# A change to a kernel

A Trainium2 kernel in raw Bass. Each change is traced through the code before it is run; then its result is given, and at the end why.

## The inputs

From the reference program:

~~~python
kernel_name = 'mk_conv_seq_d4_conv_nhwc768_7300a9'
~~~

The reference program's inputs, by name, type and shape:

~~~text
x: float32 [2, 128, 128, 768]
L0_conv_w1: float32 [2, 8, 96, 96]
L0_conv_b1: float32 [2, 8, 96]
L0_conv_w2: float32 [2, 8, 96, 96]
L0_conv_b2: float32 [2, 8, 96]
L1_conv_w1: float32 [2, 8, 96, 96]
L1_conv_b1: float32 [2, 8, 96]
L1_conv_w2: float32 [2, 8, 96, 96]
L1_conv_b2: float32 [2, 8, 96]
L2_conv_w1: float32 [2, 8, 96, 96]
L2_conv_b1: float32 [2, 8, 96]
L2_conv_w2: float32 [2, 8, 96, 96]
L2_conv_b2: float32 [2, 8, 96]
L3_conv_w1: float32 [2, 8, 96, 96]
L3_conv_b1: float32 [2, 8, 96]
L3_conv_w2: float32 [2, 8, 96, 96]
L3_conv_b2: float32 [2, 8, 96]
~~~

## The kernel

This version passes the check below. Lines that stand in the diff are not repeated here, as marked.

~~~python
from contextlib import ExitStack
import numpy as np
import concourse.bass as bass
from concourse import mybir
F32 = mybir.dt.float32
ALU = mybir.AluOpType
ACT = mybir.ActivationFunctionType
P = 128
H = W = 128
KW = W // 2 + 1
HALF = H // 2
NSUM = HALF + 1
CB = 96
NLAYER = 3
LAMBDA = 0.01
ORTHO = float(H * W) ** 0.5
HARTLEY_GAIN = ORTHO / 2
CONST_SHAPES = [("dft_w", 2 * KW), ("dft_h_re", P), ("dft_h_im", P), ("idft_h", P),
                ("idft_w_sum", P), ("idft_w_diff", P), ("identity", CB),
                ("hartley_scale", 1)]
CONST_COLS = sum(n for _, n in CONST_SHAPES)
NCHUNK = HALF // 4 + 1
LOADS = [(0, 16), (112, 16), (16, 16), (96, 16), (32, 32), (64, 32)]
# ... lines 24 to 38 stand in the diff
    if k == 0:
        return [(0, 4, 0), (H - 3, 3, 4)]
    return [(4 * k, 4, 0), (H - 4 * k - 3, 4, 4)]
STORES_BEFORE = [16 * sum(len(chunk_rows(i)) for i in range(k % RING, k, RING)) for k in range(NCHUNK)]
STORES = [16 * sum(len(chunk_rows(i)) for i in range(r, NCHUNK, RING)) for r in range(RING)]
def constants():
    def cos(a):
        return np.cos(2 * np.pi * (a % 128) / 128)
    def sin(a):
        return np.sin(2 * np.pi * (a % 128) / 128)
    n = np.arange(128)
    k65, k63 = np.arange(65), np.arange(1, 64)
    m = {}
    m["dft_w"] = np.hstack([cos(np.outer(n, POS)), -sin(np.outer(n, POS))])
    c_h = cos(np.outer(k65, n))
    c_h[[0, 64]] *= 0.5
    s_h = sin(np.outer(k63, n))
    m["dft_h_re"] = np.vstack([c_h, s_h])
    m["dft_h_im"] = np.vstack([c_h, -s_h])
    m["idft_h"] = np.hstack([cos(np.outer(n, k65)), sin(np.outer(n, k63))])
    edge = cos(np.outer(POS[:2], n))
    c_w, s_w = 2 * cos(np.outer(k63, n)), 2 * sin(np.outer(k63, n))
    m["idft_w_sum"] = np.vstack([edge, c_w, -s_w]) / (H * W)
    m["idft_w_diff"] = np.vstack([-edge, -s_w, -c_w]) / (H * W)
    m["identity"] = np.eye(P, CB)
    m["hartley_scale"] = np.full((P, 1), 1 / ORTHO)
    return np.ascontiguousarray(np.hstack([m[name] for name, _ in CONST_SHAPES]).astype(np.float32))
def layer_scales():
    out = np.zeros((NLAYER, P, 6), np.float32)
# ... lines 68 to 75 stand in the diff
            return ctx.enter_context(nc.sbuf_tensor(name, shape, F32))
        def sem(name):
            return ctx.enter_context(nc.semaphore(name))
        const = sb("const", [P, CONST_COLS])
        mat, at = {}, 0
        for name, cols in CONST_SHAPES:
            mat[name] = const[:, at:at + cols]
            at += cols
        Xt = sb("X", [P, CB * P])
        X = Xt[:, :].rearrange("p (c s) -> p c s", s=P)
        St = sb("S", [P, KW * 2 * P])
        S = St[0:CB, :].rearrange("c (k t s) -> c k t s", t=2, s=P)
        Sflat = St[0:CB, :]
        V = St[:, 0:P * CB].rearrange("p (h c) -> p h c", c=CB)
        Tt = sb("T", [P, KW * 2 * CB])
# ... lines 91 to 112 stand in the diff
        bank = ctx.enter_context(nc.psum_tensor("bank", [P, 8, 512], F32))
# ... lines 114 to 137 stand in the diff
            return bank[0:CB, 4 + j % 4, :]
        def b_cols(j):
            return slice(4 * j * P, min(4 * j + 4, 2 * KW) * P)
        def t_bank(j):
            return bank[:, j % 4, 0:4 * CB]
        def c_bank(j):
# ... lines 144 to 149 stand in the diff
        def take_turn(copy, j, e):
            copy(ZT[:, :, 4 * j:4 * j + 4].rearrange("p c s -> p s c"),
                 t_bank(j).rearrange("p (s c) -> p s c", c=CB)).then_inc(t_taken[e], 1)
# ... lines 153 to 158 stand in the diff
            def load(g, image, chan):
                h0, n = LOADS[g]
                src = x[bass.ds(image, 1), h0:h0 + n, :, bass.ds(chan, CB)]
                sp.dma_start(landing[:, h0:h0 + n, :],
                             src.rearrange("a h w c -> w (a h) c")).then_inc(rows_loaded[g], 16)
            for g in range(len(LOADS)):
                load(g, 0, 0)
            sp.dma_start(const[:, :], consts).then_inc(const_loaded, 16)
            with sp.Fori(0, n_unit) as u:
                image, chan = sp.snap(u % n_img), sp.snap((u // n_img) * CB)
                following = sp.snap((u + 1) % n_unit)
                image1, chan1 = sp.snap(following % n_img), sp.snap((following // n_img) * CB)
                sp.wait_ge(b_done, u * N_B + N_B)
                for g in range(len(LOADS)):
                    load(g, image1, chan1)
                for k in range(NCHUNK):
                    sp.wait_ge(rows_ready, u * NCHUNK + (k + 2))
                    for h0, n, at in chunk_rows(k):
                        dst = out[bass.ds(image, 1), h0:h0 + n, :, bass.ds(chan, CB)]
                        sp.dma_start(dst.rearrange("a h w c -> w (a h) c"),
                                     rows_out[k % RING][:, at:at + n, :]).then_inc(stored[k % RING], 16)
            for r in range(RING):
# ... lines 181 to 254 stand in the diff
            def forward(u):
                pe.wait_ge(x_ready, (u + 1) * NCHUNK)
                for j in range(N_A):
                    if j >= 4:
                        pe.wait_ge(a_taken, u * N_A + (j - 3))
                    for i in range(3):
                        last = mm(a_bank(j)[:, i * 2 * KW:(i + 1) * 2 * KW], X[:, 3 * j + i, :], mat["dft_w"],
                                  start=True, stop=True)
                    last.then_inc(a_done, 1)
                    if j == 1:
                        pe.wait_ge(rows_ready, u * NCHUNK + 1)
                pe.wait_ge(a_taken, u * N_A + N_A)
                for j in range(N_B):
                    if j >= 4:
                        pe.wait_ge(b_taken[j % 2], u * len(range(j % 2, N_B, 2)) + ((j - 4) // 2 + 1))
                    for q in range(4 * j, min(4 * j + 4, 2 * KW)):
                        i = q - 4 * j
# ... lines 272 to 292 stand in the diff
                        o = t_bank(j)[:, i * CB:(i + 1) * CB]
                        pos, part = (s, 0) if s < KW else (s - KW + 2, 1)
                        last = mm(o, S[:, pos, part, :], mat["identity"][0:CB, :], start=True, stop=s >= 2)
                        if s < 2:
                            last = mm(o, S[:, pos, 1, :], mat["identity"][0:CB, :], start=False, stop=True)
                    last.then_inc(t_done, 1)
                for e in range(2):
                    pe.wait_ge(t_taken[e], (u + 1) * (N_T // 2))
                for j in range(N_C):
                    if j >= 4:
                        pe.wait_ge(c_taken[j % 2], u * (N_C // 2) + ((j - 4) // 2 + 1))
                    for i in range(4):
                        last = mm(c_bank(j)[:, i * P:(i + 1) * P], ZT[:, 4 * j + i, :], mat["idft_h"],
                                  start=True, stop=True)
                    last.then_inc(c_done, 1)
                for e in range(2):
                    pe.wait_ge(c_taken[e], (u + 1) * (N_C // 2))
                for k in range(NCHUNK):
                    if k >= 3:
                        pe.wait_ge(rows_ready, u * NCHUNK + (k - 1))
                    even, odds = d_banks(k)
                    h0, n = 4 * k, min(4, NSUM - 4 * k)
                    s = 1 if n == 1 or k == 0 else 0
                    if n > s:
                        mm(odds[:, s * CB:n * CB], mat["idft_w_diff"], V[:, HALF + h0 + s:HALF + h0 + n, :],
                           start=True, stop=True)
                    mm(even[:, 0:n * CB], mat["idft_w_sum"], V[:, h0:h0 + n, :], start=True,
                       stop=True).then_inc(d_done, 1)
# ... lines 321 to 381 stand in the diff
                    take_turn(copy, j, 0)
                for j in range(0, N_C, 2):
                    act.wait_ge(c_done, u * N_C + (j + 1))
                    take_c(copy, j, 0)
                for k in range(NCHUNK - 1):
                    act.wait_ge(d_done, u * NCHUNK + (k + 1))
                    if k >= 2:
                        act.wait_ge(rows_ready, u * NCHUNK + k)
                    s = 1 if k == 0 else 0
                    copy(odd[k % 2][:, s:4, :], d_banks(k)[1][:, s * CB:4 * CB].rearrange("p (h c) -> p h c", c=CB)).then_inc(odd_ready, 1)
        @block.vector
# ... lines 393 to 414 stand in the diff
                dve.wait_ge(edge_step, e0 + 1)
                for t in range(parts):
                    last = dve.scalar_tensor_tensor(edge[:, t], y[t], lo, edge[:, t], ALU.min, ALU.add)
# ... lines 418 to 458 stand in the diff
                    take_turn(dve.tensor_copy, j, 1)
                for j in range(1, N_C, 2):
                    dve.wait_ge(c_done, u * N_C + (j + 1))
                    take_c(dve.tensor_copy, j, 1)
                for k in range(NCHUNK):
                    if k < NCHUNK - 1:
                        dve.wait_ge(odd_ready, u * (NCHUNK - 1) + (k + 1))
                    else:
                        dve.wait_ge(d_done, u * NCHUNK + NCHUNK)
                    dve.wait_ge(stored[k % RING], u * STORES[k % RING] + (1 + STORES_BEFORE[k]))
                    n = min(4, NSUM - 4 * k)
                    s = 1 if n == 1 or k == 0 else 0
                    even = d_banks(k)[0][:, 0:n * CB].rearrange("p (h c) -> p h c", c=CB)
                    o = rows_out[k % RING]
                    if s:
                        last = dve.tensor_copy(o[:, 0, :], even[:, 0, :])
                    if n > s:
                        dve.tensor_tensor(o[:, s:n, :], even[:, s:n, :], odd[k % 2][:, s:n, :], ALU.add)
                        last = dve.tensor_tensor(o[:, 4:4 + n - s, :][:, ::-1, :], even[:, s:n, :], odd[k % 2][:, s:n, :],
                                                 ALU.subtract)
                    last.then_inc(rows_ready, 1)
def build(nc, arrays, shape):
    ins = {}
# ... lines 482 to 488 stand in the diff
    w1 = np.stack([ws[f"L{n}_conv_w1"] for n in range(NLAYER)])
# ... lines 490 to 503 stand in the diff
        "hb1": c(ws["L3_conv_b1"][0][:, :, None]),
        "consts": constants(),
    }
def kernel(**inputs):
    import concourse.bacc as _bacc
    from concourse.bass_utils import run_bass_kernel_spmd as _run
    ws = {k: np.asarray(v) for k, v in inputs.items() if k != "x"}
    arrays = lay_out(np.asarray(inputs["x"]), ws)
    nc = _bacc.Bacc("TRN2", target_bir_lowering=False, num_devices=1)
    build(nc, arrays, arrays["x"].shape)
    r = _run(nc, [arrays], core_ids=[0])
    return r.results[0]["out"]
~~~

## The check

Each version is built for the chip and then run in the instruction-level simulator with its race detector on. The run must end, and the outputs must be finite and agree with the reference within bounds. A version can fail by a data race, a semaphore race, a deadlock, NaN or inf, wrong values, a read of memory that it has not written, or a refusal by the build. The simulator fills memory that was never written with NaN and refuses most reads of bytes that still belong to an earlier tile. The race detector takes semaphore waits and drains, with what follows from them, as order. Queue order serves between TensorE's matmuls and transposes, except in the row-tile case below; on another engine it does not order a compute instruction's write after an earlier compute instruction's read, whatever the distance. It also counts as data races, when nothing orders them, two engines on one PSUM bank and 32-partition quadrant, reads included; two matmuls from different row tiles of one tiling mode into one bank and quadrant; and two Pool instructions in which different Q7 cores both read or both write the same 16 partitions, the cores being counted from each operand's start partition. A wait on an engine's compute instruction covers its earlier compute instructions. Most reads of SBUF or PSUM bytes last written under another tensor's name are refused, padding included.

## Change 1, to the kernel above

~~~diff
--- before.py
+++ after.py
@@ -24,15 +24,27 @@
 LOAD_OF = [1] * 4 + [3] * 4 + [5] * 9
 N_A = CB // 3
 N_B = -(-2 * KW // 4)
-GROUPS = [(0, 2)] + [(p, min(4, KW - p)) for p in range(2, KW, 4)]
+GROUPS = [(p, min(4, KW - p)) for p in range(2, KW, 4)]
+EDGES = len(GROUPS) // 2
+GROUPS[EDGES:EDGES] = [GROUPS.pop(), (0, 2)]
+EDGES = GROUPS.index((0, 2))
 N_G = len(GROUPS)
+N_COMPLEX = NLAYER * N_G
+N_STEP = (NLAYER + 1) * N_G
 N_T = P // 4
 N_C = CB // 4
 POS = np.array([0, HALF] + list(range(1, HALF)))
-RING = 3
-HIN_RING = 3
+RING = 5
+COMB_RING = 3
 def group_of(position):
-    return max(g for g, (p, n) in enumerate(GROUPS) if p <= position)
+    return next(g for g, (p, n) in enumerate(GROUPS) if p <= position < p + n)
+def product(s, t=0):
+    return 3 * min(s, N_COMPLEX) + max(0, s - N_COMPLEX) + t
+def step_before(s, t):
+    n = product(s, t) - 4
+    return None if n < 0 else next(b for b in range(s, -1, -1) if product(b) <= n)
+def b_groups(position, e):
+    return len(range(e, position // 2 + 1, 2))
 def chunk_rows(k):
     if k == NCHUNK - 1:
         return [(HALF, 1, 0)]
@@ -68,8 +80,9 @@
     for layer in range(NLAYER):
         f, g = (1 / ORTHO, ORTHO) if layer == 0 else (1.0, 1.0)
         out[layer] = [f, -f, g, -g, LAMBDA * g, -LAMBDA * g]
+        out[layer, CB, 3] = g
     return out
-def spectral_layers(nc, x, w1, w2, b1, scales, hw1, hw2, hb1, consts, out, n_img, n_blk):
+def spectral_layers(nc, x, w1, w2, b1, b2, scales, hw1, hw2, hb1, consts, out, n_img, n_blk):
     n_unit = n_img * n_blk
     with ExitStack() as ctx:
         def sb(name, shape):
@@ -91,22 +104,28 @@
         T = Tt[:, :].rearrange("p (k t c) -> p k t c", t=2, c=CB)
         ZT = Tt[:, 0:CB * P].rearrange("p (c s) -> p c s", s=P)
         landing = Tt[:, 0:H * CB].rearrange("p (h c) -> p h c", c=CB)
-        O1 = [sb(f"O1_{i}", [CB + 1, 2, 4 * P]) for i in range(2)]
-        hin = [sb(f"hin{i}", [CB, 4 * P]) for i in range(HIN_RING)]
+        O1 = [sb(f"O1_{i}", [CB + 1, 3, 4 * P]) for i in range(2)]
+        comb = [sb(f"comb{i}", [CB, 4 * P]) for i in range(COMB_RING)]
         edge = sb("edge", [CB, 2, 2, P])
-        odd = [sb(f"odd{i}", [P, 4, CB]) for i in range(2)]
-        rows_out = [sb(f"rows_out{i}", [P, 8, CB]) for i in range(RING)]
+        scratch = sb("scratch", [P, 24 * P])
+        odd = [scratch[:, 4 * i * CB:4 * (i + 1) * CB].rearrange("p (h c) -> p h c", c=CB) for i in range(2)]
+        rows_out = [St[:, (P + 8 * i) * CB:(P + 8 * i + 8) * CB].rearrange("p (h c) -> p h c", c=CB) for i in range(RING)]
+        mix_shared, mlp_shared = [[scratch[0:CB, (2 * m + i) * 4 * P:(2 * m + i + 1) * 4 * P] for i in range(2)]
+                                  for m in range(2)]
+        Y = scratch[0:CB, 16 * P:24 * P].rearrange("c (t k) -> c t k", t=2)
         w1_in = sb("w1_in", [CB, 2, CB])
-        w2_in = sb("w2_in", [CB + 1, 2, CB])
+        w2_in = sb("w2_in", [CB, 2, CB])
         b1_in = sb("b1_in", [CB, 2])
         scale_in = sb("scale_in", [P, 6])
         hw1_in = sb("hw1_in", [CB, CB])
         hw2_in = sb("hw2_in", [CB + 1, CB])
         hb1_in = sb("hb1_in", [CB, 1])
-        M1 = sb("M1", [CB, 2, 2, CB])
-        M2 = sb("M2", [CB + 1, 2, 2, CB])
-        bias1 = sb("bias1", [CB, 2])
-        lam = sb("lam", [P, 2])
+        M1 = [sb(f"M1_{i}", [CB, 3, CB]) for i in range(2)]
+        M2 = [sb(f"M2_{i}", [CB + 1, 3, CB]) for i in range(2)]
+        M1_next = sb("M1_next", [CB, 3, CB])
+        M2_next = sb("M2_next", [CB + 1, 3, CB])
+        bias1 = [sb(f"bias1_{i}", [CB, 2]) for i in range(2)]
+        lam = [sb(f"lam{i}", [P, 2]) for i in range(2)]
         HM1 = sb("HM1", [CB, CB])
         HM2 = sb("HM2", [CB + 1, CB])
         hbias1 = sb("hbias1", [CB, 1])
@@ -114,24 +133,30 @@
         const_loaded = sem("const_loaded")
         rows_loaded = [sem(f"rows_loaded{g}") for g in range(len(LOADS))]
         weights_loaded, hweights_loaded = sem("weights_loaded"), sem("hweights_loaded")
-        w1_ready, w2_ready, hw_ready = sem("w1_ready"), sem("w2_ready"), sem("hw_ready")
+        w_ready, hw_ready = sem("w_ready"), sem("hw_ready")
         ones_set = sem("ones_set")
         x_ready = sem("x_ready")
         a_done, a_lower, a_taken = sem("a_done"), sem("a_lower"), sem("a_taken")
         b_done, b_taken = sem("b_done"), [sem("b_taken_act"), sem("b_taken_dve")]
         t_done, t_taken = sem("t_done"), [sem("t_taken_act"), sem("t_taken_dve")]
         c_done, c_taken = sem("c_done"), [sem("c_taken_act"), sem("c_taken_dve")]
-        hin_ready = sem("hin_ready")
+        comb_ready = sem("comb_ready")
+        mix_shared_done, mix_shared_ready = sem("mix_shared_done"), sem("mix_shared_ready")
+        mlp_shared_done, mlp_shared_ready = sem("mlp_shared_done"), sem("mlp_shared_ready")
+        mix_taken, relu_done, y_ready = sem("mix_taken"), sem("relu_done"), sem("y_ready")
+        next_ready = sem("next_ready")
         mix_done, o1_ready = sem("mix_done"), sem("o1_ready")
         mlp_done, z_upper = sem("mlp_done"), sem("z_upper")
         s_updated = sem("s_updated")
         edge_step = sem("edge_step")
         d_done, odd_ready, rows_ready = sem("d_done"), sem("odd_ready"), sem("rows_ready")
         stored = [sem(f"stored{r}") for r in range(RING)]
-        def mix_banks(i):
-            return [bank[0:CB, 2 * (i % 2) + t, :] for t in range(2)]
-        def mlp_banks(i):
-            return [bank[0:CB, 4 + 2 * (i % 2) + t, :] for t in range(2)]
+        def mix_bank(s, t=0):
+            return bank[0:CB, product(s, t) % 4, 0:GROUPS[s % N_G][1] * P]
+        def mlp_bank(s, t=0):
+            return bank[0:CB, 4 + product(s, t) % 4, 0:GROUPS[s % N_G][1] * P]
+        def columns(s):
+            return slice(0, GROUPS[s % N_G][1] * P)
         def a_bank(j):
             return bank[:, j % 4, 0:3 * 2 * KW]
         def b_bank(j):
@@ -144,6 +169,10 @@
             return bank[:, 4 + j % 4, :]
         def d_banks(k):
             return [bank[:, (4, 6, 2)[k % 3] + t, :] for t in range(2)]
+        def wait_for_stores(eng, u, j):
+            if b_cols(j).stop > P * CB >= b_cols(j - 2 if j > 1 else j).stop:
+                for ring in range(RING):
+                    eng.wait_ge(stored[ring], u * STORES[ring] + 1)
         def take_b(copy, j, b0, e):
             cols = b_cols(j)
             copy(Sflat[:, cols], b_bank(j)[:, 0:cols.stop - cols.start]).then_inc(b_taken[e], 1)
@@ -153,6 +182,23 @@
         def take_c(copy, j, e):
             copy(V[:, :, 4 * j:4 * j + 4].rearrange("p h c -> p c h"),
                  c_bank(j).rearrange("p (c h) -> p c h", h=P)).then_inc(c_taken[e], 1)
+        def fold(eng, k, u):
+            if k == LOAD_OF.index(LOAD_OF[k]):
+                for g in (LOAD_OF[k] - 1, LOAD_OF[k]):
+                    eng.wait_ge(rows_loaded[g], (u + 1) * 16)
+            h0, n = 4 * k, min(4, NSUM - 4 * k)
+            if n == 1 or k == 0:
+                a = landing[:, h0, :]
+                ins = eng.tensor_tensor(X[:, :, h0], a, a, ALU.add)
+                if n == 1:
+                    ins.then_inc(x_ready, 1)
+                    return
+                h0, n = 1, 3
+            a = landing[:, h0:h0 + n, :]
+            b = landing[:, H - h0 - n + 1:H - h0 + 1, :][:, ::-1, :]
+            eng.tensor_tensor(X[:, :, h0:h0 + n].rearrange("p c s -> p s c"), a, b, ALU.add)
+            eng.tensor_tensor(X[:, :, HALF + h0:HALF + h0 + n].rearrange("p c s -> p s c"), a, b,
+                               ALU.subtract).then_inc(x_ready, 1)
         block = ctx.enter_context(nc.Block())
         @block.sync
         def _(sp):
@@ -181,74 +227,84 @@
                 sp.wait_ge(stored[r], 1 + n_unit * STORES[r])
         @block.gpsimd
         def _(pool):
-            def fold(k, u):
-                if k == LOAD_OF.index(LOAD_OF[k]):
-                    for g in (LOAD_OF[k] - 1, LOAD_OF[k]):
-                        pool.wait_ge(rows_loaded[g], (u + 1) * 16)
-                h0, n = 4 * k, min(4, NSUM - 4 * k)
-                if n == 1 or k == 0:
-                    a = landing[:, h0, :]
-                    ins = pool.tensor_tensor(X[:, :, h0], a, a, ALU.add)
-                    if n == 1:
-                        ins.then_inc(x_ready, 1)
-                        return
-                    h0, n = 1, 3
-                a = landing[:, h0:h0 + n, :]
-                b = landing[:, H - h0 - n + 1:H - h0 + 1, :][:, ::-1, :]
-                pool.tensor_tensor(X[:, :, h0:h0 + n].rearrange("p c s -> p s c"), a, b, ALU.add)
-                pool.tensor_tensor(X[:, :, HALF + h0:HALF + h0 + n].rearrange("p c s -> p s c"), a, b,
-                                   ALU.subtract).then_inc(x_ready, 1)
-            for k in range(NCHUNK):
-                fold(k, 0)
+            for k in range(0, NCHUNK, 2):
+                fold(pool, k, 0)
+            def combine(u, s):
+                p0, n = GROUPS[s % N_G]
+                if s < N_G:
+                    for e in range(2):
+                        pool.wait_ge(b_taken[e], u * len(range(e, N_B, 2)) + b_groups(p0 + n - 1, e))
+                else:
+                    pool.wait_ge(s_updated, u * N_STEP + (s - N_G + 2))
+                if s >= COMB_RING:
+                    pool.wait_ge(mix_done, u * N_STEP + (s - COMB_RING + 1))
+                pool.tensor_tensor(comb[s % COMB_RING][:, 0:n * P].rearrange("c (k s) -> c k s", s=P),
+                                   S[:, p0:p0 + n, 0, :], S[:, p0:p0 + n, 1, :],
+                                   ALU.add if s < N_COMPLEX else ALU.subtract).then_inc(comb_ready, 1)
+            def load_weights(index, layer):
+                pool.dma_start(w1_in[:, :, :], w1[bass.ds(index, 1)].rearrange("a c t o -> c (a t) o")).then_inc(weights_loaded, 16)
+                pool.dma_start(w2_in[:, :, :], w2[bass.ds(index, 1)].rearrange("a c t o -> c (a t) o")).then_inc(weights_loaded, 16)
+                pool.dma_start(M2_next[CB:CB + 1, 1:3, :], b2[bass.ds(index, 1)]).then_inc(weights_loaded, 16)
+                pool.dma_start(b1_in[:, :], b1[bass.ds(index, 1)].rearrange("a c t -> c (a t)")).then_inc(weights_loaded, 16)
+                pool.dma_start(scale_in[:, :], scales[layer]).then_inc(weights_loaded, 16)
+            def prepare_weights(u, layer):
+                it = u * NLAYER + layer
+                pool.wait_ge(weights_loaded, (it + 1) * 80)
+                for nxt, w in ((M1_next, w1_in), (M2_next, w2_in)):
+                    pool.tensor_tensor(nxt[0:CB, 1, :], w[0:CB, 1, :], w[0:CB, 0, :], ALU.subtract)
+                    pool.tensor_scalar(nxt[0:CB, 0, :], w[0:CB, 0, :], 1.0, None, ALU.mult)
+                    last = pool.tensor_tensor(nxt[0:CB, 2, :], w[0:CB, 0, :], w[0:CB, 1, :], ALU.add)
+                last.then_inc(next_ready, 1)
+                pool.wait_ge(next_ready, it + 1)
+                b = layer % 2
+                if layer:
+                    pool.wait_ge(s_updated, u * N_STEP + (layer - 1) * N_G + 1)
+                scale_weights(M1[b], M1_next, 0)
+                scale_weights(M2[b], M2_next, 2)
+                pool.tensor_copy(bias1[b][:, :], b1_in[:, :])
+                pool.tensor_copy(lam[b][:, :], scale_in[:, 4:6]).then_inc(w_ready, 1)
+                pool.wait_ge(w_ready, it + 1)
+            def scale_weights(m, nxt, column):
+                rows = m.shape[0]
+                pool.tensor_tensor(m[:, 0:2, :].rearrange("c t o -> c (t o)"), nxt[:, 0:2, :].rearrange("c t o -> c (t o)"),
+                                   scale_in[0:rows, column:column + 1].to_broadcast([rows, 2 * CB]), ALU.mult)
+                return pool.tensor_tensor(m[:, 2, :], nxt[:, 2, :],
+                                          scale_in[0:rows, column + 1:column + 2].to_broadcast([rows, CB]), ALU.mult)
             pool.wait_ge(const_loaded, 16)
+            pool.wait_ge(ones_set, 3)
             with pool.Fori(0, n_unit) as u:
                 block_of = pool.snap(u // n_img)
-                for layer in range(NLAYER):
-                    it = u * NLAYER + layer
-                    g0 = (u * (NLAYER + 1) + layer) * N_G
-                    index = pool.snap(layer * n_blk + block_of)
-                    pool.dma_start(w1_in[:, :, :], w1[bass.ds(index, 1)].rearrange("a c t o -> c (a t) o")).then_inc(weights_loaded, 16)
-                    pool.dma_start(w2_in[:, :, :], w2[bass.ds(index, 1)].rearrange("a c t o -> c (a t) o")).then_inc(weights_loaded, 16)
-                    pool.dma_start(b1_in[:, :], b1[bass.ds(index, 1)].rearrange("a c t -> c (a t)")).then_inc(weights_loaded, 16)
-                    pool.dma_start(scale_in[:, :], scales[layer]).then_inc(weights_loaded, 16)
-                    pool.wait_ge(weights_loaded, (it + 1) * 64)
-                    if layer:
-                        pool.wait_ge(mix_done, g0)
-                    f, nf, g, ng = (scale_in[:, n:n + 1] for n in range(4))
-                    pool.tensor_tensor(M1[:, 0, :, :].rearrange("c t o -> c (t o)"), w1_in[:, :, :].rearrange("c t o -> c (t o)"),
-                                       f[0:CB].to_broadcast([CB, 2 * CB]), ALU.mult)
-                    pool.tensor_scalar(M1[:, 1, 0, :], w1_in[:, 1, :], nf[0:CB], None, ALU.mult)
-                    pool.tensor_scalar(M1[:, 1, 1, :], w1_in[:, 0, :], f[0:CB], None, ALU.mult).then_inc(w1_ready, 1)
-                    if layer:
-                        pool.wait_ge(s_updated, g0 + 1)
-                    pool.tensor_tensor(M2[:, 0, :, :].rearrange("c t o -> c (t o)"), w2_in[:, :, :].rearrange("c t o -> c (t o)"),
-                                       g[0:CB + 1].to_broadcast([CB + 1, 2 * CB]), ALU.mult)
-                    pool.tensor_copy(bias1[:, :], b1_in[:, :])
-                    pool.tensor_copy(lam[:, :], scale_in[:, 4:6])
-                    pool.tensor_scalar(M2[0:CB, 1, 0, :], w2_in[0:CB, 1, :], ng[0:CB], None, ALU.mult)
-                    pool.tensor_scalar(M2[0:CB, 1, 1, :], w2_in[0:CB, 0, :], g[0:CB], None, ALU.mult).then_inc(w2_ready, 1)
-                    if layer == 0:
-                        pool.wait_ge(a_done, u * N_A + N_A)
-                    for k in range(layer * NCHUNK // NLAYER, (layer + 1) * NCHUNK // NLAYER):
-                        fold(k, u + 1)
-                    pool.wait_ge(w2_ready, it + 1)
-                pool.dma_start(hw1_in[:, :], hw1[bass.ds(block_of, 1)].rearrange("a c o -> c (a o)")).then_inc(hweights_loaded, 16)
-                pool.dma_start(hw2_in[:, :], hw2[bass.ds(block_of, 1)].rearrange("a c o -> c (a o)")).then_inc(hweights_loaded, 16)
-                pool.dma_start(hb1_in[:, :], hb1[bass.ds(block_of, 1)].rearrange("a c o -> c (a o)")).then_inc(hweights_loaded, 16)
-                pool.wait_ge(hweights_loaded, (u + 1) * 48)
-                pool.tensor_tensor(HM1[:, :], hw1_in[:, :], mat["hartley_scale"][0:CB].to_broadcast([CB, CB]), ALU.mult)
-                pool.tensor_copy(hbias1[:, :], hb1_in[:, :])
-                pool.tensor_scalar(HM2[:, :], hw2_in[:, :], HARTLEY_GAIN, None, ALU.mult).then_inc(hw_ready, 1)
-                g0 = (u * (NLAYER + 1) + NLAYER) * N_G
-                for i, (p0, n) in enumerate(GROUPS):
-                    pool.wait_ge(s_updated, g0 + (i + 2 - N_G))
-                    if i >= HIN_RING:
-                        pool.wait_ge(mix_done, g0 + (i + 1 - HIN_RING))
-                    pool.tensor_tensor(hin[i % HIN_RING][:, 0:n * P].rearrange("c (k s) -> c k s", s=P),
-                                       S[:, p0:p0 + n, 0, :], S[:, p0:p0 + n, 1, :],
-                                       ALU.subtract).then_inc(hin_ready, 1)
+                load_weights(pool.snap(block_of), 0)
+                prepare_weights(u, 0)
+                for ahead in range(2):
+                    combine(u, ahead)
+                for s in range(N_COMPLEX):
+                    layer, i = divmod(s, N_G)
+                    pool.wait_ge(relu_done, u * N_COMPLEX + (s + 1))
+                    o = O1[s % 2]
+                    pool.tensor_tensor(o[0:CB, 2, columns(s)], o[0:CB, 0, columns(s)], o[0:CB, 1, columns(s)],
+                                       ALU.add).then_inc(o1_ready, 1)
+                    combine(u, s + 2)
+                    k = s - N_G
+                    if 0 <= k < NCHUNK:
+                        fold(pool, k, u + 1)
+                    if i == 0 and layer + 1 < NLAYER:
+                        load_weights(pool.snap((layer + 1) * n_blk + block_of), layer + 1)
+                    if i == 0 and layer + 1 == NLAYER:
+                        pool.dma_start(hw1_in[:, :], hw1[bass.ds(block_of, 1)].rearrange("a c o -> c (a o)")).then_inc(hweights_loaded, 16)
+                        pool.dma_start(hw2_in[:, :], hw2[bass.ds(block_of, 1)].rearrange("a c o -> c (a o)")).then_inc(hweights_loaded, 16)
+                        pool.dma_start(hb1_in[:, :], hb1[bass.ds(block_of, 1)].rearrange("a c o -> c (a o)")).then_inc(hweights_loaded, 16)
+                    if i == EDGES and layer + 1 < NLAYER:
+                        prepare_weights(u, layer + 1)
+                    if i == EDGES and layer + 1 == NLAYER:
+                        pool.wait_ge(hweights_loaded, (u + 1) * 48)
+                        pool.tensor_tensor(HM1[:, :], hw1_in[:, :], mat["hartley_scale"][0:CB].to_broadcast([CB, CB]), ALU.mult)
+                        pool.tensor_copy(hbias1[:, :], hb1_in[:, :])
+                        pool.tensor_scalar(HM2[:, :], hw2_in[:, :], HARTLEY_GAIN, None, ALU.mult).then_inc(hw_ready, 1)
+                for s in range(N_COMPLEX + 2, N_STEP):
+                    combine(u, s)
                 pool.wait_ge(hw_ready, u + 1)
-                pool.wait_ge(mlp_done, g0 + N_G)
+                pool.wait_ge(mlp_done, u * N_STEP + N_STEP)
         @block.tensor
         def _(pe):
             mm = pe.matmul
@@ -272,21 +328,57 @@
                         last = mm(b_bank(j)[:, i * P:(i + 1) * P], T[:, q // 2, q % 2, :],
                                   mat[("dft_h_re", "dft_h_im")[q % 2]], start=True, stop=True)
                     last.then_inc(b_done, 1)
-            def layer_groups(g0, mix, mlp, before_mlp):
-                for i in range(N_G + 1):
-                    if i < N_G:
-                        mix(i, *GROUPS[i]).then_inc(mix_done, 1)
-                    if i >= 1:
-                        j = i - 1
-                        if j == 0:
-                            before_mlp()
-                        pe.wait_ge(o1_ready, g0 + (j + 1))
-                        pe.wait_ge(s_updated, g0 + (1 if j < 2 else j))
-                        mlp(j, *GROUPS[j]).then_inc(mlp_done, 1)
-            def inverse(u, s0):
+            def wait_for_bank(u, s, t, waited, complex_taken, taken, taken_base):
+                b = step_before(s, t)
+                if b is None or b in waited:
+                    return
+                waited.add(b)
+                if b < N_COMPLEX:
+                    pe.wait_ge(complex_taken, u * N_COMPLEX + (b + 1))
+                else:
+                    pe.wait_ge(taken, u * N_STEP + (b + 1 + taken_base))
+            def layers(u):
+                mix_waited, mlp_waited = set(), set()
+                for s in range(N_STEP + 1):
+                    if s < N_STEP:
+                        b = s // N_G % 2
+                        if s % N_G == 0:
+                            if s < N_COMPLEX:
+                                pe.wait_ge(w_ready, u * NLAYER + (s // N_G + 1))
+                            else:
+                                pe.wait_ge(hw_ready, u + 1)
+                        pe.wait_ge(comb_ready, u * N_STEP + (s + 1))
+                        v = comb[s % COMB_RING][:, columns(s)]
+                        wait_for_bank(u, s, 0, mix_waited, mix_taken, o1_ready, 0)
+                        if s < N_COMPLEX:
+                            p0, n = GROUPS[s % N_G]
+                            mm(mix_bank(s), M1[b][:, 0, :], v, start=True, stop=True).then_inc(mix_shared_done, 1)
+                            for t in (1, 2):
+                                wait_for_bank(u, s, t, mix_waited, mix_taken, o1_ready, 0)
+                                last = mm(mix_bank(s, t).rearrange("c (k s) -> c k s", s=P), M1[b][:, t, :],
+                                          S[:, p0:p0 + n, t - 1, :], start=True, stop=True)
+                        else:
+                            last = mm(mix_bank(s), HM1[:, :], v, start=True, stop=True)
+                        last.then_inc(mix_done, 1)
+                    if s >= 1:
+                        j = s - 1
+                        b = j // N_G % 2
+                        o1 = O1[j % 2]
+                        pe.wait_ge(o1_ready, u * N_STEP + (j + 1))
+                        wait_for_bank(u, j, 0, mlp_waited, y_ready, s_updated, 1)
+                        if j < N_COMPLEX:
+                            mm(mlp_bank(j), M2[b][0:CB, 0, :], o1[0:CB, 2, columns(j)], start=True,
+                               stop=True).then_inc(mlp_shared_done, 1)
+                            for t in (1, 2):
+                                wait_for_bank(u, j, t, mlp_waited, y_ready, s_updated, 1)
+                                last = mm(mlp_bank(j, t), M2[b][:, t, :], o1[:, t - 1, columns(j)], start=True, stop=True)
+                        else:
+                            last = mm(mlp_bank(j), HM2[:, :], o1[:, 0, columns(j)], start=True, stop=True)
+                        last.then_inc(mlp_done, 1)
+            def inverse(u):
                 for j in range(N_T):
                     slots = range(4 * j, 4 * j + 4)
-                    pe.wait_ge(s_updated, s0 + (2 + max(group_of(s if s < KW else s - KW + 2) for s in slots)))
+                    pe.wait_ge(s_updated, u * N_STEP + (N_COMPLEX + 2 + max(group_of(s if s < KW else s - KW + 2) for s in slots)))
                     if j >= 4:
                         pe.wait_ge(t_taken[j % 2], u * (N_T // 2) + ((j - 4) // 2 + 1))
                     for i, s in enumerate(slots):
@@ -321,61 +413,51 @@
             pe.wait_ge(const_loaded, 16)
             with pe.Fori(0, n_unit) as u:
                 forward(u)
-                with pe.Fori(0, NLAYER) as layer:
-                    it = pe.snap(u * NLAYER + layer + 1)
-                    g0 = pe.snap((u * (NLAYER + 1) + layer) * N_G)
-                    for e in range(2):
-                        pe.wait_ge(b_taken[e], (u + 1) * len(range(e, N_B, 2)))
-                    pe.wait_ge(w1_ready, it)
-                    def mix(i, p0, n):
-                        for t in range(2):
-                            o = mix_banks(i)[t][:, 0:n * P].rearrange("c (k s) -> c k s", s=P)
-                            for part in range(2):
-                                last = mm(o, M1[:, part, t, :], S[:, p0:p0 + n, part, :], start=part == 0, stop=part == 1)
-                        return last
-                    def mlp(i, p0, n):
-                        for t in range(2):
-                            o = mlp_banks(i)[t][:, 0:n * P]
-                            mm(o, M2[:, 0, t, :], O1[i % 2][:, 0, 0:n * P], start=True, stop=False)
-                            last = mm(o, M2[0:CB, 1, t, :], O1[i % 2][0:CB, 1, 0:n * P], start=False, stop=True)
-                        return last
-                    layer_groups(g0, mix, mlp, lambda: pe.wait_ge(w2_ready, it))
-                g0 = pe.snap((u * (NLAYER + 1) + NLAYER) * N_G)
-                pe.wait_ge(hw_ready, u + 1)
-                def hmix(i, p0, n):
-                    pe.wait_ge(hin_ready, u * N_G + (i + 1))
-                    return mm(mix_banks(i)[0][:, 0:n * P], HM1[:, :], hin[i % HIN_RING][:, 0:n * P],
-                              start=True, stop=True)
-                def hmlp(i, p0, n):
-                    return mm(mlp_banks(i)[0][:, 0:n * P], HM2[:, :], O1[i % 2][:, 0, 0:n * P], start=True, stop=True)
-                layer_groups(g0, hmix, hmlp, lambda: None)
-                inverse(u, g0)
+                layers(u)
+                inverse(u)
         @block.scalar
         def _(act):
             def copy(o, i):
                 return act.activation(o, i, ACT.Copy)
-            def relu_groups(g0, parts, bias):
-                for i, (p0, n) in enumerate(GROUPS):
-                    act.wait_ge(mix_done, g0 + (i + 1))
-                    if i >= 2:
-                        act.wait_ge(mlp_done, g0 + (i - 1))
-                    for t in range(parts):
-                        last = act.activation(O1[i % 2][0:CB, t, 0:n * P], mix_banks(i)[t][:, 0:n * P], ACT.Relu,
-                                              bias=bias[:, t:t + 1])
-                    last.then_inc(o1_ready, 1)
+            def layers(u):
+                for s in range(N_COMPLEX + 1):
+                    c = u * N_COMPLEX + s
+                    if s < N_COMPLEX:
+                        act.wait_ge(mix_shared_done, c + 1)
+                        if s >= 2:
+                            act.wait_ge(mix_taken, c - 1)
+                        copy(mix_shared[s % 2][:, columns(s)], mix_bank(s)).then_inc(mix_shared_ready, 1)
+                    if s >= 1:
+                        j = s - 1
+                        act.wait_ge(mlp_shared_done, c)
+                        if j >= 2:
+                            act.wait_ge(y_ready, c - 2)
+                        copy(mlp_shared[j % 2][:, columns(j)], mlp_bank(j)).then_inc(mlp_shared_ready, 1)
+                    if s < N_COMPLEX:
+                        b = s // N_G % 2
+                        if s % N_G == 0:
+                            act.wait_ge(w_ready, u * NLAYER + (s // N_G + 1))
+                        act.wait_ge(mix_taken, c + 1)
+                        for t in range(2):
+                            o = O1[s % 2][0:CB, t, columns(s)]
+                            last = act.activation(o, o, ACT.Relu, bias=bias1[b][:, t:t + 1])
+                        last.then_inc(relu_done, 1)
+                act.wait_ge(hw_ready, u + 1)
+                for s in range(N_COMPLEX, N_STEP):
+                    act.wait_ge(mix_done, u * N_STEP + (s + 1))
+                    act.wait_ge(mlp_done, u * N_STEP + (s - 1))
+                    act.activation(O1[s % 2][0:CB, 0, columns(s)], mix_bank(s), ACT.Relu,
+                                   bias=hbias1[:, 0:1]).then_inc(o1_ready, 1)
             with act.Fori(0, n_unit) as u:
                 for j in range(N_A):
                     act.wait_ge(a_lower, u * N_A + (j + 1))
                     copy(T[0:NSUM, :, :, 3 * j:3 * j + 3].rearrange("p k t c -> p c t k"),
                          a_bank(j)[0:NSUM].rearrange("p (c t k) -> p c t k", t=2, k=KW)).then_inc(a_taken, 1)
                 for j in range(0, N_B, 2):
+                    wait_for_stores(act, u, j)
                     act.wait_ge(b_done, u * N_B + (j + 1))
                     take_b(copy, j, None, 0)
-                with act.Fori(0, NLAYER) as layer:
-                    act.wait_ge(w2_ready, u * NLAYER + layer + 1)
-                    relu_groups(act.snap((u * (NLAYER + 1) + layer) * N_G), 2, bias1)
-                act.wait_ge(hw_ready, u + 1)
-                relu_groups(act.snap((u * (NLAYER + 1) + NLAYER) * N_G), 1, hbias1)
+                layers(u)
                 act.wait_ge(x_ready, (u + 2) * NCHUNK)
                 for j in range(0, N_T, 2):
                     act.wait_ge(t_done, u * N_T + (j + 1))
@@ -393,22 +475,25 @@
         def _(dve):
             for i in range(2):
                 dve.memset(O1[i][CB:CB + 1, :, :], 1.0).then_inc(ones_set, 1)
-            dve.wait_ge(ones_set, 2)
+            dve.memset(M2_next[CB:CB + 1, 0, :], 0.0).then_inc(ones_set, 1)
+            dve.wait_ge(ones_set, 3)
             dve.memset(edge[:, 0, :, :], 0.0).then_inc(s_updated, 1)
             dve.memset(edge[:, 1, :, :], 0.0).then_inc(rows_ready, 1)
             for r in range(RING):
                 dve.memset(rows_out[r][:, :, :], 0.0).then_inc(stored[r], 1)
-            def add_shrunk(i, g0, p0, n, parts, hi, lo):
+            def add_shrunk(u, s, y, hi, lo):
+                p0, n = GROUPS[s % N_G]
                 for op, limit, signal in ((ALU.max, hi, z_upper), (ALU.min, lo, s_updated)):
-                    for t in range(parts):
-                        s = S[:, p0:p0 + n, t, :]
-                        last = dve.scalar_tensor_tensor(s, mlp_banks(i)[t][:, 0:n * P].rearrange("c (k s) -> c k s", s=P),
-                                                        limit, s, op, ALU.add)
+                    for t, part in enumerate(y):
+                        v = S[:, p0:p0 + n, t, :]
+                        last = dve.scalar_tensor_tensor(v, part.rearrange("c (k s) -> c k s", s=P), limit, v, op, ALU.add)
                     last.then_inc(signal, 1)
                     if signal is z_upper:
-                        dve.wait_ge(z_upper, g0 + (i + 1))
-            def add_edges(g0, e0, parts, hi, lo, factor):
-                y = [mlp_banks(0)[t][:, 0:2 * P].rearrange("c (k s) -> c k s", s=P) for t in range(parts)]
+                        dve.wait_ge(z_upper, u * N_STEP + (s + 1))
+            def add_edges(u, s, y, hi, lo, factor):
+                parts = len(y)
+                y = [part.rearrange("c (k s) -> c k s", s=P) for part in y]
+                e0 = u * (3 * (NLAYER + 1)) + 3 * (s // N_G)
                 for t in range(parts):
                     last = dve.tensor_scalar(edge[:, t], y[t], hi, None, ALU.max)
                 last.then_inc(edge_step, 1)
@@ -418,41 +503,66 @@
                 last.then_inc(edge_step, 1)
                 dve.wait_ge(edge_step, e0 + 2)
                 for t in range(parts):
-                    s = S[:, 0:2, t, :]
-                    last = dve.scalar_tensor_tensor(s, edge[:, t], factor, s, ALU.mult, ALU.add)
+                    v = S[:, 0:2, t, :]
+                    last = dve.scalar_tensor_tensor(v, edge[:, t], factor, v, ALU.mult, ALU.add)
                 last.then_inc(edge_step, 1)
                 dve.wait_ge(edge_step, e0 + 3)
                 for t in range(parts):
                     f = factor if t == 0 else -factor
-                    s = S[:, 0:2, t, :]
-                    dve.scalar_tensor_tensor(s[:, :, 0:1], edge[:, t, :, 0:1], f, s[:, :, 0:1], ALU.mult, ALU.add)
-                    last = dve.scalar_tensor_tensor(s[:, :, 1:P], edge[:, t, :, 1:P][:, :, ::-1], f, s[:, :, 1:P],
+                    v = S[:, 0:2, t, :]
+                    dve.scalar_tensor_tensor(v[:, :, 0:1], edge[:, t, :, 0:1], f, v[:, :, 0:1], ALU.mult, ALU.add)
+                    last = dve.scalar_tensor_tensor(v[:, :, 1:P], edge[:, t, :, 1:P][:, :, ::-1], f, v[:, :, 1:P],
                                                     ALU.mult, ALU.add)
                 last.then_inc(z_upper, 1)
-                dve.wait_ge(z_upper, g0 + 1)
+                dve.wait_ge(z_upper, u * N_STEP + (s + 1))
                 dve.memset(edge[:, 0, 0, 0:1], 0.0).then_inc(s_updated, 1)
-            def update_groups(g0, e0, parts, hi, lo, factor):
-                for i, (p0, n) in enumerate(GROUPS):
-                    dve.wait_ge(mlp_done, g0 + (i + 1))
-                    if i == 0:
-                        add_edges(g0, e0, parts, hi, lo, factor)
+            def layers(u):
+                for s in range(N_STEP + 1):
+                    c, g = u * N_COMPLEX + s, u * N_STEP + s
+                    if s < N_COMPLEX:
+                        dve.wait_ge(mix_shared_ready, c + 1)
+                        if s >= 2:
+                            dve.wait_ge(mlp_done, g - 1)
+                        dve.wait_ge(mix_done, g + 1)
+                        for t, own in ((1, 1), (0, 2)):
+                            last = dve.tensor_tensor(O1[s % 2][0:CB, t, columns(s)], mix_bank(s, own),
+                                                     mix_shared[s % 2][:, columns(s)], ALU.add)
+                        last.then_inc(mix_taken, 1)
+                    if s == 0:
+                        continue
+                    j = s - 1
+                    add = add_edges if j % N_G == EDGES else add_shrunk
+                    if j < N_COMPLEX:
+                        dve.wait_ge(mlp_shared_ready, c)
+                        dve.wait_ge(mlp_done, g)
+                        if j >= 1:
+                            dve.wait_ge(s_updated, g)
+                        for t, own in ((1, 1), (0, 2)):
+                            last = dve.tensor_tensor(Y[:, t, columns(j)], mlp_bank(j, own),
+                                                     mlp_shared[j % 2][:, columns(j)], ALU.add)
+                        last.then_inc(y_ready, 1)
+                        if j % N_G == 0:
+                            dve.wait_ge(w_ready, u * NLAYER + (j // N_G + 1))
+                        dve.wait_ge(y_ready, c)
+                        b = j // N_G % 2
+                        y = [Y[:, t, columns(j)] for t in range(2)]
+                        add(u, j, y, lam[b][0:CB, 0:1], lam[b][0:CB, 1:2], *([0.5] if add is add_edges else []))
                     else:
-                        add_shrunk(i, g0, p0, n, parts, hi, lo)
+                        dve.wait_ge(mlp_done, g)
+                        limit = LAMBDA * HARTLEY_GAIN
+                        add(u, j, [mlp_bank(j)], limit, -limit, *([1.0] if add is add_edges else []))
+            for k in range(1, NCHUNK, 2):
+                fold(dve, k, 0)
             with dve.Fori(0, n_unit) as u:
                 for j in range(N_A):
                     dve.wait_ge(a_done, u * N_A + (j + 1))
                     dve.tensor_copy(T[HALF:P, :, :, 3 * j:3 * j + 3].rearrange("p k t c -> p c t k"),
                                     a_bank(j)[HALF:P].rearrange("p (c t k) -> p c t k", t=2, k=KW)[:, :, ::-1, :]).then_inc(a_lower, 1)
                 for j in range(1, N_B, 2):
+                    wait_for_stores(dve, u, j)
                     dve.wait_ge(b_done, u * N_B + (j + 1))
                     take_b(dve.tensor_copy, j, None, 1)
-                with dve.Fori(0, NLAYER) as layer:
-                    it = dve.snap(u * (NLAYER + 1) + layer)
-                    dve.wait_ge(w2_ready, u * NLAYER + layer + 1)
-                    update_groups(dve.snap(it * N_G), dve.snap(it * 3), 2, lam[0:CB, 0:1], lam[0:CB, 1:2], 0.5)
-                it = u * (NLAYER + 1) + NLAYER
-                update_groups(dve.snap(it * N_G), dve.snap(it * 3), 1, LAMBDA * HARTLEY_GAIN,
-                              -LAMBDA * HARTLEY_GAIN, 1.0)
+                layers(u)
                 dve.wait_ge(x_ready, (u + 2) * NCHUNK)
                 for j in range(1, N_T, 2):
                     dve.wait_ge(t_done, u * N_T + (j + 1))
@@ -482,7 +592,7 @@
     for name, a in arrays.items():
         ins[name] = nc.dram_tensor(name, a.shape, F32, kind="ExternalInput").ap()
     out = nc.dram_tensor("out", shape, F32, kind="ExternalOutput").ap()
-    spectral_layers(nc, ins["x"], ins["w1"], ins["w2"], ins["b1"], ins["scales"], ins["hw1"], ins["hw2"],
+    spectral_layers(nc, ins["x"], ins["w1"], ins["w2"], ins["b1"], ins["b2"], ins["scales"], ins["hw1"], ins["hw2"],
                     ins["hb1"], ins["consts"], out, shape[0], shape[3] // CB)
 def lay_out(x, ws):
     c = np.ascontiguousarray
@@ -490,14 +600,14 @@
     w2 = np.stack([ws[f"L{n}_conv_w2"] for n in range(NLAYER)])
     b1 = np.stack([ws[f"L{n}_conv_b1"] for n in range(NLAYER)])
     b2 = np.stack([ws[f"L{n}_conv_b2"] for n in range(NLAYER)])
-    w2 = np.concatenate([w2, b2[:, :, :, None, :]], axis=3)
     hw2 = np.concatenate([ws["L3_conv_w2"][0], ws["L3_conv_b2"][0][:, None, :]], axis=1)
     n = NLAYER * w1.shape[2]
     return {
         "x": c(x),
         "w1": c(w1.transpose(0, 2, 3, 1, 4)).reshape(n, CB, 2, CB),
-        "w2": c(w2.transpose(0, 2, 3, 1, 4)).reshape(n, CB + 1, 2, CB),
+        "w2": c(w2.transpose(0, 2, 3, 1, 4)).reshape(n, CB, 2, CB),
         "b1": c(b1.transpose(0, 2, 3, 1)).reshape(n, CB, 2),
+        "b2": c(b2[:, ::-1].transpose(0, 2, 1, 3)).reshape(n, 1, 2, CB),
         "scales": layer_scales(),
         "hw1": c(ws["L3_conv_w1"][0]),
         "hw2": c(hw2),
~~~

### Trace

1. The diff in order:
   - Constants: `GROUPS` reordered, `RING` 5, `COMB_RING` 3, new helpers `product`, `step_before`, `b_groups`. Scales gain `out[layer, CB, 3]`; `b2` is a new input.
   - Buffers: `odd`, `mix_shared`, `mlp_shared`, `Y` move into `scratch`; `rows_out` moves into `St`; `M1`, `M2`, `lam`, `bias1` are doubled.
   - Semaphores and banks: `w_ready`, `comb_ready`, shared/taken/y semaphores; mix on banks 0-3, mlp on 4-7, by `product % 4`.
   - `wait_for_stores` added; `fold` hoisted, with an engine parameter.
   - Pool, TensorE, ScalarE and VectorE layer loops rewritten with three products per step. VectorE gets odd initial folds.
   - Host: `w2` loses its bias row; `b2` is separate.

2. Constants. `KW` is 65. Sixteen groups from 2 to 62; `pop` takes (62,3), and it and (0,2) go in at index 8. So `N_G` = 17, `EDGES` = 9, `N_COMPLEX` = 51, `N_STEP` = 68. `group_of` searches by range, so the new order is harmless.

3. Space, bytes per partition.
   - const 3468, X 49152, S 66560, T 49920: 169100.
   - O1 12288, comb 6144, edge 2048, scratch 12288: 201868.
   - Inputs 2340: 204208. M1 and M2 with next, bias and lam 6944: 211152. HM1, HM2, hbias1 772: 211924.
   - It fits by about 900 before small padding (rounding every tensor to 32 bytes adds 204).

4. `rows_out` in `St`: ring 4 ends at (128+40)*96 = 16128 of 16640, after V's 12288. Could B copies overwrite rows still being stored? `b_cols(j)` crosses 12288 at j = 24 (stop 12800, j = 22 stops at 11776) and j = 25 (stop 13312, j = 23 stops at 12288). Each engine waits there for all five rings at `u * STORES[ring] + 1`, the full count of earlier units. That closes it.

5. Algebra. `M1` is f*w0, f*(w1-w0), -f*(w0+w1). Shared is w0(a+b); with own 1 it gives w0 b + w1 a (t = 1), with own 2 it gives w0 a - w1 b (t = 0). The bias row is 0, b2[1], b2[0], scaled by g, g, and g through `out[layer, CB, 3]`. Values match the old form. The source `b2[bass.ds(index, 1)]` is [1,1,2,96] against destination [1,2,96]: 192 elements each; nothing printed shows a rank check.

6. Banks. Mix step s takes products 3s to 3s+2. `step_before(s,0)` holds 3s-4, step s-2; t = 1 gives step s-1. At s = 10: products 30, 31, 32 on banks 2, 3, 0, waits for steps 8 and 9. `mix_taken` comes from VectorE, which first waited for ScalarE's `mix_shared_ready`, so both readers are covered. At s = 51, product 153, bank 1, waits for 149, step 49. The last, s = 67, is product 169 and waits for 165, step 63, through `o1_ready`. Clean.

7. `o1_ready` has two incrementers. Can ScalarE's increment for step 51 overtake Pool's for step 50? ScalarE's iteration s = 51 first waits `mlp_shared_done` at 51, and that matmul waits `o1_ready` at 51, so Pool's increment is already there. Ordered.

8. Weight buffers. Layer 2's preparation, at s = 26, waits `s_updated` at u*68+18, so all 17 steps of layer 0 are finished before `M1[0]` and `lam[0]` are overwritten. The five loads are waited for in full at 80. `M2_next[CB:CB+1, 0, :]` is zeroed by VectorE and Pool waits `ones_set` at 3. No fault here.

9. `fold` on VectorE. The lines are `for k in range(1, NCHUNK, 2): fold(dve, k, 0)` and, inside, `if k == LOAD_OF.index(LOAD_OF[k]):` guarding the waits on `rows_loaded`. Does an odd k ever reach those waits? `LOAD_OF = [1] * 4 + [3] * 4 + [5] * 9`: the first indices are 0 for value 1, 4 for value 3 and 8 for value 5. All are even.
   - k = 1: `LOAD_OF.index(1)` is 0, no wait. It reads landing rows 4..6+1, thus 4 to 7, and the mirror rows 128-8+1 = 121 to 124, from loads 0 and 1.
   - k = 5: index 4, no wait. Rows 20 to 23 and 105 to 108, loads 2 and 3.
   - k = 15: index 8, no wait. Rows 60 to 63 and 65 to 68, loads 4 and 5.
   Formerly one engine folded k = 0 to 16 in order, so its waits at 0, 4 and 8 covered the following ones. Splitting by parity leaves all three waits on Pool.

10. Could anything else order VectorE behind the loads? Before these folds VectorE does the memsets and `dve.wait_ge(ones_set, 3)`, which only its own memsets increment. No wait on `rows_loaded`, `x_ready` or a Pool signal precedes them. With no Pool signal waited for, Pool's waits do not order VectorE; the skill's overview says engines run in parallel and synchronise through semaphores alone. The loads are issued on the sync queue at kernel start and signal only `rows_loaded`. So each odd fold's read of `landing` is unordered with the DMA write of the same bytes of T. Timing may also have VectorE see bytes still NaN, but the missing order holds on every schedule.

11. Later units: all seventeen folds run on Pool at s = 17 to 33, with k = 0, 4, 8 waiting at (u+2)*16, so they are ordered. The removed `a_done` wait is replaced by `relu_done`, which follows later matmuls.

12. The forecast is a data race between the landing DMAs and VectorE's odd folds in the prologue. It is met first, before any matmul; NaN or a read of unwritten bytes is the same fault seen by timing, ranked below the race. The remaining rewrite looks ordered.

Verdict before the run: it fails with a data race (chance of passing: 4 in 100).

### Result

The version read memory that it had not written, or went out of bounds.

~~~text
RuntimeError: Attempt to read data for sbuf tensor T (id: 9) accessed memory that's uninitialized
~~~

## Trying a fix

Steps 9 and 10 found this fault. Sbuf tensor T (id: 9) holds `landing`; VectorE's prologue folds start at k = 1 and skip every `rows_loaded` wait. Waiting at the first even and first odd k of each load group gives each engine its own order.

~~~diff
--- before.py
+++ after.py
@@ -184,5 +184,5 @@
                  c_bank(j).rearrange("p (c h) -> p c h", h=P)).then_inc(c_taken[e], 1)
         def fold(eng, k, u):
-            if k == LOAD_OF.index(LOAD_OF[k]):
+            if k - LOAD_OF.index(LOAD_OF[k]) < 2:
                 for g in (LOAD_OF[k] - 1, LOAD_OF[k]):
                     eng.wait_ge(rows_loaded[g], (u + 1) * 16)
~~~

VectorE now waits for both loads of a group at k = 1, 5 and 9, Pool still at 0, 4 and 8; Pool's repeated waits in the loop are already met. The next unit's loads follow `b_done`, which follows `x_ready` and these waits, so no uncounted increment races. No space or count changes. The remaining risk is a second fault in the rewritten layer loops, hidden because the run stopped in the prologue. Chance of passing: 82 in 100.

The patched version passed the check.

The pass confirms that waits on both loads of a group cure the missing order, and that no second fault showed in the layer loops; the patched version was not run on a chip. The parity split stays. The edit adds, beside the waits that VectorE needs, only waits that are already met: Pool in the loop also tests `rows_loaded` at k = 1, 5 and 9. Waits in VectorE's block ahead of its fold loop would also do.

## Why change 1 failed

A wait orders the engine that executes it, and another engine only when that one waits for something signalled afterwards. In the unchanged kernel Pool ran every fold in order, so its waits also covered the folds after them. Engines run in parallel and synchronise only through semaphores, so on a chip VectorE could fold stale bytes into X.

The trace in hindsight. Steps 9 and 10 found the cause, but step 12 ranked it wrongly: "NaN or a read of unwritten bytes is the same fault seen by timing, ranked below the race." That assumed the race report comes first. One printed fact pointed to an unwritten read. Nothing in the prologue writes T before the loads, so an early read finds memory never written, which the check lists as a failure of its own.

Step 3's figures hold on a recount of the printed shapes, and the patched version builds, so space held.

Step 11's waits in later units stand, since one engine runs all of those folds.

To carry over. When a loop whose waits fire only at some indices is split between engines, list which indices each engine gets and check that each still meets a wait. If the unguarded read is of a buffer's first contents, an unwritten read may be reported before any race.
